# A change to a kernel

A Trainium2 kernel in raw Bass. Each change is traced through the code before it is run; then its result is given, and at the end why.

## The inputs

From the reference program:

~~~python
kernel_name = 'mk_gnn_resnorm_d4_gnn_r64_47b4f7'
~~~

The reference program's inputs, by name, type and shape:

~~~text
x: float32 [50000, 128]
src: int32 [25000]
dst: int32 [25000]
edge_attr_128: float32 [25000, 128]
edge_type_10: int32 [25000]
L0_gnn_relation_weights: float32 [10, 128, 128]
L0_gnn_relation_bias: float32 [10, 128]
L0_gnn_w_self: float32 [128, 128]
L0_gnn_b_self: float32 [128]
L0_gnn_ln_gamma: float32 [128]
L0_gnn_ln_beta: float32 [128]
L1_gnn_W: float32 [128, 128]
L1_gnn_b: float32 [128]
L2_gnn_mlp_w1: float32 [256, 64]
L2_gnn_mlp_b1: float32 [64]
L2_gnn_mlp_w2: float32 [64, 1]
L2_gnn_mlp_b2: float32 [1]
L2_gnn_conv_w: float32 [128, 128]
L2_gnn_conv_b: float32 [128]
L3_gnn_question_emb: float32 [128]
~~~

## The kernel

This version passes the check below. Parts that the changes do not touch are left out, as marked.

~~~python
import concourse.bass as bass
from concourse import mybir
from contextlib import ExitStack
def gnn_kernel(nc, x, src, dst, edge_attr, edge_type, rel_w, rel_b, w_self, b_self, ln_g, ln_b,
               w1, b1, mlp_w1, mlp_b1, mlp_w2, mlp_b2, conv_w, conv_b, q_emb, out):
    f32, i32, bf16 = mybir.dt.float32, mybir.dt.int32, mybir.dt.bfloat16
    ALU, ACT, AX = mybir.AluOpType, mybir.ActivationFunctionType, mybir.AxisListType
    N, D = x.shape
    W = D + 1
    E = src.shape[0]
    R = rel_w.shape[0]
    H = mlp_w1.shape[1]
# ... lines 13 to 18 stand in the diff
    EP, EC, EB = 125, E // 125, 8
    NB = EC // EB
    MC, MG = 128, 4
    MB = MG * MC
    NMB = -(-E // MB)
# ... lines 24 to 29 left out
    PARTS = 3
# ... lines 31 to 33 left out
    with ctx:
        scope = [ctx]
        def sb(name, shape, dt=f32):
            return scope[0].enter_context(nc.sbuf_tensor(name, shape, dt))
        def sem(name):
            return ctx.enter_context(nc.semaphore(name))
        def dram(name, rows, cols, dt=f32):
            return nc.dram_tensor(name, (rows, cols), dt, kind="Internal").ap()
        msg0 = dram("msg0", E + GE, D)
        rec = dram("rec", E + GE, 4, i32)
        dst_row = dram("dst_row", 1, E + GE)
# ... lines 45 to 48 left out
        x2w = dram("x2w", NPAD, W)
        x3 = dram("x3", NPAD, D)
        h1 = dram("h1", NPAD, D)
        extra = dram("extra", NPAD + P, D)
# ... lines 53 to 60 stand in the diff
        eps_col = sb("eps_col", [P, 1])
        zero_pad = sb("zero_pad", [P, K * D])
        rec_pad = sb("rec_pad", [P, K, 4], i32)
# ... lines 64 to 72 left out
        mw1 = sb("mw1", [D, 2, H])
# ... lines 74 to 83 left out
        typ_n = sb("typ_n", [EP, EC], i32)
        dstf = sb("dstf", [EP, EC])
        typf = sb("typf", [EP, EC])
# ... lines 87 to 98 stand in the diff
        ew_n, wc_n, ws_n = ssq, dotq, nrm
# ... lines 100 to 111 left out
        rec_tab = sb("rec_tab", [P, NG, K, 4], i32)
        drel_tab = sb("drel_tab", [P, NG, K])
        ew16 = sb("ew16", [P, 4, K, PARTS + 1], bf16)
        node_id = sb("node_id", [P, NG, J])
        stage_ctx = ctx.enter_context(ExitStack())
        scope[0] = stage_ctx
        CB = 11
        cmp_t = sb("cmp_t", [EP, CB, EC])
# ... lines 120 to 128 left out
        rel_1h = sb("rel_1h", [PARTS * R, 2, MB], bf16)
# ... lines 130 to 141 left out
        xa = sb("xa", [P, RING, J, D])
# ... lines 143 to 149 stand in the diff
        mva = sb("mva", [P, 4, J, 2])
# ... lines 151 to 170 left out
        sT = sb("sT", [P, 2, J, GE])
        xdT = sb("xdT", [D, 2, GE])
# ... lines 173 to 175 left out
        dst_bc = sb("dst_bc", [P, RING, GE])
        extra_deg = xb[:, :, :, :].rearrange("p a j d -> p (a j d)")[:, 0:NG * J * 2].rearrange("p (g j t) -> p g j t", j=J, t=2)
        xe = sT[:, :, :, :].rearrange("p a j e -> p (a j e)").rearrange("p (u j d) -> p u j d", j=J, d=D)
# ... lines 179 to 187 stand in the diff
            def at(self, p, g, k=None):
                return ((g + self.passes.index(p) * NG) * self.per) + (self.per if k is None else k)
# ... lines 190 to 192 left out
        dve_own = sem("dve_own")
# ... lines 194 to 196 left out
        count_sums = sem("count_sums")
        wsT_steps = sem("wsT_steps")
        e0_ready = sem("e0_ready")
# ... lines 200 to 204 left out
        pads_out = sem("pads_out")
        rec_out = sem("rec_out")
# ... lines 207 to 215 left out
        msg_Z = sem("msg_Z")
        msg_act = sem("msg_act")
# ... lines 218 to 224 stand in the diff
        table_ready = sem("table_ready")
# ... lines 226 to 253 left out
        xe_in = [sem(f"xe_in{i}") for i in range(4)]
        nums_out = sem("nums_out")
        deg_in = sem("deg_in")
# ... lines 257 to 263 stand in the diff
        T_done = PerGroup("T_done", (0, 1, 2, 4))
# ... lines 265 to 287 left out
        hp_done = PerGroup("hp_done", (2,))
# ... lines 289 to 298 left out
        def uses(u, ring):
            return (NG - u + ring - 1) // ring
        def run_steps(eng, stages):
            top = NG - 1 + max(lag for lag, _ in stages)
            for s in range(top + 1):
                for lag, stage in stages:
                    if 0 <= s - lag < NG:
                        stage(s - lag, (s - lag) % RING, (s - lag) // RING)
# ... lines 307 to 313 left out
        def cut(g, size):
            return slice(g * size, (g + 1) * size) if isinstance(g, int) else bass.ds(g * size, size)
        def early(g, k):
            return isinstance(g, int) and g < k
        PASS = [dict(gather=None, a=x, b=None, out=x1),
# ... lines 319 to 324 left out
        A_PASSES = [p for p, ps in enumerate(PASS) if ps["a"] is not None]
        G_PASSES = [p for p, ps in enumerate(PASS) if ps["gather"] is not None]
        O_PASSES = [p for p, ps in enumerate(PASS) if ps["out"] is not None]
# ... lines 328 to 342 stand in the diff
        def store_of(eng, p):
            def stage(g, u, n):
                eng.wait_ge(o_done.sem, o_done.at(p, g))
                rows = flat(o, u % 4)
                if p == len(PASS) - 1 and isinstance(g, int) and g == NG - 1:
                    r0 = g * GN
# ... lines 349 to 367 stand in the diff
            return r[:, u % 4, :, :]
        def cell(table, g, j, t=None):
            if t is None:
                return table[:, g, j:j + 1] if isinstance(g, int) else table[:, bass.ds(g, 1), j]
            return table[:, g, j, t:t + 1] if isinstance(g, int) else table[:, bass.ds(g, 1), j, t]
# ... lines 373 to 387 left out
        def _(sp):
# ... lines 389 to 425 left out
            def attr_load(i):
                if i >= AR:
                    sp.wait_ge(attr_mul, i - AR + 1)
                    sp.wait_ge(attr_sq, i - AR + 1)
                for lo, hi in ((0, 112), (112, EP)):
                    sp.dma_start(attr[lo:hi, i % AR, :], attr_v[lo:hi, cut(i, EB * D)]).then_inc(attr_in[i % AR], 16)
            def type_load(b):
                if b >= 2:
                    sp.wait_ge(msg_sel, b - 1)
                sp.dma_start(typ_bc[:, b % 2, :], typ16[0:1, cut(b, MB)].to_broadcast((P, MB))).then_inc(typ_in[b % 2], 16)
            sp.wait_ge(typ_out, 32)
# ... lines 437 to 444 stand in the diff
                    sp.wait_ge(rec_done, 1)
# ... lines 446 to 461 stand in the diff
                with sp.Fori(0, (NPAD + P) // P // K) as i:
                    sp.dma_start(extra.rearrange("(p r) d -> p (r d)", p=P)[:, cut(i, K * D)], zero_pad[:, :]).then_inc(cleared, 16)
                sp.wait_ge(cleared, (PRE.index(p) + 1) * 16 * ((NPAD + P) // P // K))
# ... lines 465 to 470 left out
                if p == 0:
                    with sp.Fori(0, EC) as c:
                        sp.wait_ge(chunk_go, start_of(0, c))
                        sp.sem_inc(started, 1)
                        sp.dma_start(rows_s, msg0[0:E, :].rearrange("(p c) d -> p (c d)", p=EP)[:, cut(c, D)]).then_inc(one_msg, 16)
                sp.wait_ge(extra_ready, PRE.index(p) + 1)
# ... lines 477 to 480 left out
            for p, ps in enumerate(PASS):
                if p == 3:
                    continue
# ... lines 484 to 520 stand in the diff
                        run_steps(sp, stores + [(4, load_extra), (0, load)])
# ... lines 522 to 532 stand in the diff
                    if ps["out"] is not None:
                        sp.wait_ge(stored[q], 16 * (O_PASSES.index(p) + 1) * uses(q, 4) + tail)
                sp.sem_inc(table_ready, 1)
        @block.gpsimd
        def _(pool):
# ... lines 538 to 547 left out
            nc.gpsimd.memset(ones_col[:, :], 1.0)
# ... lines 549 to 557 stand in the diff
            nc.gpsimd.affine_select(out=half_ident[:, :], in_=half_ident[:, :], compare_op=ALU.not_equal, fill=0.5, base=0,
                                    pattern=[[-1, P]], channel_multiplier=1)
            nc.gpsimd.affine_select(out=ident[:, :], in_=ident[:, :], compare_op=ALU.not_equal, fill=1.0, base=0,
                                    pattern=[[-1, P]], channel_multiplier=1).then_inc(consts, 1)
# ... lines 562 to 568 left out
            def attr_times_q(i):
                pool.wait_ge(attr_in[i % AR], (i // AR) * 32 + 32)
                if i >= AR:
                    pool.wait_ge(sum_used, i - AR + 1)
                nc.gpsimd.tensor_tensor(out=prod[:, i % AR, :].rearrange("p (c d) -> p c d", d=D),
                                        in0=attr[:, i % AR, :].rearrange("p (c d) -> p c d", d=D),
                                        in1=qb[0:EP, :].unsqueeze(1).to_broadcast((EP, EB, D)), op=ALU.mult).then_inc(attr_mul, 1)
            pool.wait_ge(weights_in, 16 * NW)
# ... lines 577 to 584 stand in the diff
                pool.wait_ge(clear_done, PRE.index(p) + 1)
                if p == 0:
                    nc.gpsimd.memset(lower, 1.0).then_inc(lower_made, 1)
                    pool.wait_ge(lower_made, 1)
                    nc.gpsimd.affine_select(out=lower, in_=lower, compare_op=ALU.is_gt, fill=0.0, base=0,
                                            pattern=[[-1, EP]], channel_multiplier=1).then_inc(lower_made, 1)
# ... lines 591 to 645 left out
        def _(act):
            def square(i):
                act.wait_ge(attr_in[i % AR], (i // AR) * 32 + 32)
                if i >= AR:
                    act.wait_ge(sum_used, i - AR + 1)
                nc.scalar.activation(prod2[:, i % AR, :], attr[:, i % AR, :], ACT.Square).then_inc(attr_sq, 1)
            def msg_copy(b):
                act.wait_ge(msg_Z, b + 1)
# ... lines 654 to 656 left out
            def msg_store(b):
                act.wait_ge(msg_act, b + 1)
                act.dma_start(msg0[cut(b, MB), :].rearrange("(c p) d -> p c d", p=MC), msum[:, b % 2, :, :]).then_inc(msg_out[b % 2], 16)
# ... lines 660 to 667 stand in the diff
                    nc.scalar.activation(qn[:, 1:2], qn[:, 0:1], ACT.Sqrt).then_inc(norm_steps, 1)
# ... lines 669 to 672 left out
            def walk():
                gT1, dT1, hh1, th1 = gT[:, 0, 0, 0:EP], gT[:, 1, 0, 0:EP], hh[:, 0, 0, 0:EP], th[0:EP, 0, 0:1]
                with act.Fori(0, EC) as c:
# ... lines 676 to 679 left out
                    nc.scalar.activation(hh1, bank[4][0:H, 0:EP], ACT.Gelu, bias=mb1[:, 0:1]).then_inc(one_hh, 1)
                    act.wait_ge(one_log, c + 1)
                    nc.scalar.activation(th1, bank[5][0:EP, 0:1], ACT.Tanh, scale=0.5, bias=mb2h[0:EP, 0:1]).then_inc(one_th, 1)
            def normed(p, source):
                def stage(g, u, n):
# ... lines 685 to 691 stand in the diff
                                                   scale=rsb[:, u % 4, j:j + 1], bias=nbb[:, u % 4, j:j + 1])
                    ins.then_inc(o_done.sem, 1)
                return stage
            def sd(p, var, to, m, done):
                def stage(g, u, n):
                    act.wait_ge(var.sem, var.at(p, g))
                    nc.scalar.activation(to[:, u % 4, :], m[:, u % 4, :, 1], ACT.Sqrt, bias=eps_col[:, 0:1]).then_inc(done.sem, 1)
# ... lines 699 to 753 left out
        def _(dve):
            chain = [0]
            def link(ins):
                chain[0] += 1
                ins.then_inc(dve_own, 1)
                dve.wait_ge(dve_own, chain[0])
# ... lines 760 to 801 left out
            def attr_sums(i):
                dve.wait_ge(attr_sq, i + 1)
                nc.vector.tensor_reduce(out=ssq[:, cut(i, EB)], in_=prod2[:, i % AR, :].rearrange("p (c d) -> p c d", d=D), axis=AX.X, op=ALU.add)
                dve.wait_ge(attr_mul, i + 1)
# ... lines 806 to 830 stand in the diff
                link(nc.vector.tensor_copy(flag_col[:, :], bank[5][0:EP, 0:1]))
            def edge_records():
# ... lines 833 to 839 left out
                link(nc.vector.tensor_scalar(dotq[:, :], dotq[:, :], qn[0:EP, 2:3], None, ALU.mult))
                nc.vector.tensor_copy(rec_n[:, :, 0], src_n[:, :])
                link(nc.vector.tensor_scalar(typf[:, :], dstf[:, :], 1.0, flag_col[:, 0:1], ALU.add, ALU.mult))
# ... lines 843 to 864 stand in the diff
            def walk(p):
                dve.wait_ge(clear_done, PRE.index(p) + 1)
# ... lines 867 to 919 left out
            def S_of(p, weight):
# ... lines 921 to 932 stand in the diff
# ... lines 933 to 949 left out
                def offset(self, g, u, n):
                    dve.wait_ge(self.rs_.sem, self.rs_.at(self.p, g))
                    nc.vector.scalar_tensor_tensor(out=self.nbt[:, u % 4, :], in0=self.m[:, u % 4, :, 0], scalar=-1.0,
                                                   in1=self.rst[:, u % 4, :], op0=ALU.mult, op1=ALU.mult).then_inc(self.nb_.sem, 1)
# ... lines 954 to 959 stand in the diff
                            (9, outer.offset), (4, inner.variance), (8, outer.variance)])
            def relu_sum(g, u, n):
                dve.wait_ge(H_done.sem, H_done.at(1, g))
                if not early(g, 4):
# ... lines 964 to 969 stand in the diff
            def sT_of(p, used):
                def stage(g, u, n):
                    dve.wait_ge(side_in[u], side_count(p, u, n))
# ... lines 973 to 981 stand in the diff
                dve.wait_ge(th_done.sem, th_done.at(2, g))
                nc.vector.tensor_scalar(ew16[:, u % 4, :, 0], th[:, u % 4, :], 0.5, 0.5, ALU.mult, ALU.add)
                nc.vector.tensor_scalar(col(ew_tab, g), th[:, u % 4, :], 0.5, 0.5, ALU.mult, ALU.add).then_inc(cut_done.sem, 1)
            def edge_rest(g, u, n):
                dve.wait_ge(cut_done.sem, cut_done.at(2, g, 1))
                nc.vector.tensor_tensor(out=ew_rest[:, u % 4, :], in0=col(ew_tab, g), in1=ew16[:, u % 4, :, 0], op=ALU.subtract).then_inc(cut_done.sem, 1)
# ... lines 988 to 998 left out
            def factors(g, u, n):
# ... lines 1000 to 1006 left out
                to = dinv_tab[:, g0:g + 1, :]
# ... lines 1008 to 1016 left out
                for step in range(NEWTON):
                    link(nc.vector.tensor_tensor(out=nt_a, in0=nt_y, in1=nt_y, op=ALU.mult))
                    link(nc.vector.scalar_tensor_tensor(out=nt_a, in0=nt_a, scalar=-0.5, in1=nt_d, op0=ALU.mult, op1=ALU.mult))
                    link(nc.vector.scalar_tensor_tensor(out=to if step == NEWTON - 1 else nt_y, in0=nt_a, scalar=1.5,
                                                        in1=nt_y, op0=ALU.add, op1=ALU.mult))
# ... lines 1022 to 1027 stand in the diff
                nc.vector.tensor_tensor(out=base_tab[:, :, 0:J], in0=base_tab[:, :, 0:J], in1=extra_deg[:, :, :, 0], op=ALU.add).then_inc(deg_all, 1)
# ... lines 1029 to 1040 left out
            def x2_sum(g, u, n):
# ... lines 1042 to 1044 left out
                nc.vector.tensor_tensor(out=flat(hx, u % 4), in0=bank[2 + u % 4][:, 0:J * D], in1=flat(xa, u), op=ALU.add).then_inc(sum_done.sem, 1)
            def edge_factor(g, u, n):
                dve.wait_ge(G_in[u], G_count(4, u, n))
# ... lines 1048 to 1053 stand in the diff
            walk_if_flagged(6)
            outer = norm_out(6, agg_done, lambda u: bj(u % 4))
            run_steps(dve, [(4, outer.inverse), (3, outer.sums), (0, S_of(6, simw_tab)), (4, outer.offset), (3, outer.variance)])
        @block.tensor
        def _(pe):
# ... lines 1059 to 1071 left out
            def msg_sums(b):
# ... lines 1073 to 1077 left out
                for c in range(MG):
                    to = bank[2 + b % 2][:, c * D:(c + 1) * D]
# ... lines 1080 to 1082 left out
                ins.then_inc(msg_Z, 1)
            for b in range(NMB):
# ... lines 1085 to 1093 stand in the diff
            pe.wait_ge(wsT_steps, 2)
            pe.wait_ge(e0_ready, 1)
# ... lines 1096 to 1119 left out
            def sums(p, with_extra):
                def stage(g, u, n):
# ... lines 1122 to 1128 left out
                    if with_extra:
                        pe.wait_ge(xe_in[u % 4], xe_count(p, u, n))
                    for j in range(J):
                        nc.tensor.matmul(bj(u % 4)[:, j, :], half_ident[:, :], xa[:, u, j, :], start=True, stop=False)
                        if with_extra:
                            nc.tensor.matmul(bj(u % 4)[:, j, :], ident[:, :], xe[:, u % 4, j, :], start=False, stop=False)
# ... lines 1135 to 1141 stand in the diff
                def stage(g, u, n):
                    pe.wait_ge(S_done.sem, S_done.at(p, g))
                    pe.wait_ge(xa_in[u], xa_count(p, u, n))
                    if p == 4:
                        pe.wait_ge(diag_done.sem, diag_done.at(4, g))
                    pe.wait_ge(G_in[u], G_count(p, u, n))
# ... lines 1148 to 1154 stand in the diff
                            nc.tensor.matmul(bj(u % 2)[:, j, :], xe[:, u % 4, j, :], ident[:, :], start=False, stop=False)
# ... lines 1156 to 1160 left out
            def flip(g, u, n):
                pe.wait_ge(xa_in[u], xa_count(0, u, n))
# ... lines 1163 to 1167 left out
            def self_and_messages(with_extra):
                def stage(g, u, n):
                    pe.wait_ge(Tc_done.sem, Tc_done.at(0, g))
                    pe.wait_ge(S_done.sem, S_done.at(0, g))
                    pe.wait_ge(side_in[u], side_count(0, u, n))
# ... lines 1173 to 1176 left out
                    if with_extra:
                        pe.wait_ge(xe_in[u % 4], xe_count(0, u, n))
                    for j in range(J):
# ... lines 1180 to 1187 stand in the diff
            def weighted(g, u, n):
# ... lines 1189 to 1203 left out
            def dst_rows(g, u, n):
                pe.wait_ge(sT_done.sem, sT_done.at(2, g))
# ... lines 1206 to 1213 stand in the diff
                pe.wait_ge(xdc_done.sem, xdc_done.at(2, g))
# ... lines 1215 to 1222 stand in the diff
                    pe.wait_ge(th_done.sem, th_done.at(2, g - 1))
# ... lines 1224 to 1226 left out
            def degree_sums(g, u, n):
# ... lines 1228 to 1230 left out
                for j in range(J):
# ... lines 1232 to 1242 stand in the diff
            run_steps(pe, [(8, degree_sums), (5, logits), (4, hidden), (3, dst_rows), (2, flip_sources)])
# ... lines 1244 to 1275 left out
~~~

## The check

Each version is built for the chip and then run in the instruction-level simulator with its race detector on. The run must end, and the outputs must be finite and agree with the reference within bounds. A version can fail by a data race, a semaphore race, a deadlock, NaN or inf, wrong values, a read of memory that it has not written, or a refusal by the build. The simulator fills memory that was never written with NaN and refuses most reads of bytes that still belong to an earlier tile.

## Change 1, to the kernel above

~~~diff
--- before.py
+++ after.py
@@ -13,6 +13,8 @@
     P, J, K = 128, 3, 2
     GN, GE = P * J, P * K
     NG = -(-N // GN)
+    BN, HP = GN // K, P // K
+    NBK = NG * K
     NPAD = NG * GN
     RING = 8
     LAST = N - (NG - 1) * GN
@@ -53,8 +55,9 @@
         node_num = dram("node_num", NPAD, 2)
         ident = sb("ident", [P, P])
         half_ident = sb("half_ident", [P, P])
-        node_iota = sb("node_iota", [P, J, P])
-        group_base = sb("group_base", [P, NG])
+        node_iota = sb("node_iota", [P, J, HP])
+        row_iota = sb("row_iota", [P, BN])
+        block_base = sb("block_base", [P, NBK])
         rel_id = sb("rel_id", [PARTS * R, 4])
         ones_row = sb("ones_row", [1, P])
         ones_col = sb("ones_col", [P, 1])
@@ -87,12 +90,12 @@
         dotq = sb("dotq", [EP, EC])
         ssq = sb("ssq", [EP, EC])
         rec_n = sb("rec_n", [EP, EC, 4], i32)
-        cnt = sb("cnt", [EP, NG + 1])
-        e0_row = sb("e0_row", [1, NG], i32)
+        cnt = sb("cnt", [EP, NBK + 1])
+        e0_row = sb("e0_row", [1, NBK], i32)
         nrm = sb("nrm", [EP, EC])
         next_n = sb("next_n", [EP, 1], i32)
         next_f = sb("next_f", [EP, 1])
-        size_row = sb("size_row", [1, NG + 1])
+        size_row = sb("size_row", [1, NBK + 1])
         flag_f = sb("flag_f", [1, 2])
         flag_i = sb("flag_i", [1, 1], i32)
         flag_col = sb("flag_col", [EP, 1])
@@ -143,7 +146,7 @@
         xb = sb("xb", [P, RING, J, D])
         G = sb("G", [P, RING, K, W])
         w4 = sb("w4", [P, RING, K])
-        S = sb("S", [P, RING, K, J, P])
+        S = sb("S", [P, RING, K, GN])
         yT = sb("yT", [P, 4, J, D])
         r = sb("r", [P, 4, J, D])
         st6a = sb("st6a", [P, 4, J, 6])
@@ -179,9 +182,13 @@
         bank = [ctx.enter_context(nc.psum_tensor(f"bank{i}", [P, 512], f32)) for i in range(8)]
         def bj(i):
             return bank[i][:, 0:J * D].rearrange("p (j d) -> p j d", j=J)
-        ATTR_AT = NG // CB + 4
-        REC_AT = ATTR_AT + NB
-        REC_STEP = -(-NG // (NMB - REC_AT - 2))
+        COUNTS = -(-NBK // CB)
+        SPREAD = NMB - 7
+        count_at = {c * (SPREAD - 1) // COUNTS: c for c in range(COUNTS)}
+        attr_at = {2 + i * (SPREAD - 1) // NB: i for i in range(NB)}
+        CNT_AT = SPREAD - 1
+        REC_AT = SPREAD + 3
+        assert len(count_at) == COUNTS and len(attr_at) == NB and REC_AT + 2 < NMB
         class PerGroup:
             def __init__(self, name, passes, per=1):
                 self.sem, self.passes, self.per = sem(name), passes, per
@@ -218,7 +225,6 @@
         msg_out = [sem(f"msg_out{i}") for i in range(2)]
         xa_in = [sem(f"xa_in{i}") for i in range(RING)]
         side_in = [sem(f"side_in{i}") for i in range(RING)]
-        rec_in = sem("rec_in")
         G_in = [sem(f"G_in{i}") for i in range(RING)]
         stored = [sem(f"stored{i}") for i in range(4)]
         started = sem("started")
@@ -257,7 +263,7 @@
         deg_all = sem("deg_all")
         col_ready = sem("col_ready")
         col_out = sem("col_out")
-        copied = [sem(f"copied{i}") for i in range(4)]
+        copied = [sem(f"copied{i}") for i in range(RING)]
         ALLP = (0, 1, 2, 4, 5, 6)
         S_done = PerGroup("S_done", ALLP)
         agg_done = PerGroup("agg_done", (5, 6))
@@ -328,15 +334,19 @@
         STORE_LAG = [12, 12, None, None, 12, None, None]
         G_USED = {1: T_done, 2: T_done, 4: T_done, 5: agg_done, 6: agg_done}
         DROW_PASSES = [2]
+        BY_TILE = (0, 2)
+        TILE_BLOCKS = ((1, 0, 2), (0, 0, 1), (2, 1, 2))
+        assert (J, K) == (3, 2)
+        assert LAST <= P
         BATCHES = -(-NG // RING)
         FREE = {0: (base_done, H_done), 1: (sum_done,), 2: (xd_done,), 4: (sum_done,), 5: (agg_done,), 6: (agg_done,)}
         def G_count(p, u, n):
             return (n + G_PASSES.index(p) * uses(u, RING)) * 16 * K + 16 * K
         def xa_count(p, u, n):
-            tail = 16 if u == (NG - 1) % RING and (p > 0 or (isinstance(n, int) and n == NG // RING)) else 0
-            return (n + A_PASSES.index(p) * uses(u, RING)) * 16 + 16 + tail
+            return (n + A_PASSES.index(p) * uses(u, RING)) * 16 + 16
         def side_count(p, u, n):
-            return (n + (0, 2, 6).index(p) * uses(u, RING)) * 16 + 16
+            before = {0: 0, 2: 4 * K // 2, 6: 4 * K // 2 + K}[p] * uses(u, RING)
+            return (before + (n + 1) * {0: 4 * K // 2, 2: K, 6: 1}[p]) * 16
         def stored_before(p, u, n):
             return (n * 2 + u // 4 + O_PASSES.index(p) * uses(u % 4, 4)) * 16
         full, rest = LAST // J, LAST % J
@@ -349,19 +359,29 @@
                     eng.dma_start(out[r0:r0 + full * J, :].rearrange("(p j) d -> p (j d)", j=J), rows[0:full, :]).then_inc(stored[u % 4], 16)
                     eng.dma_start(out[r0 + full * J:N, :].rearrange("(p j) d -> p (j d)", j=rest),
                                   rows[full:full + 1, 0:rest * D]).then_inc(stored[u % 4], 16)
+                elif p in BY_TILE:
+                    eng.dma_start(by_tile(PASS[p]["out"][cut(g, GN), :]), o[:, u % 4, :, :]).then_inc(stored[u % 4], 16)
                 else:
                     eng.dma_start(PASS[p]["out"][cut(g, GN), :].rearrange("(p j) d -> p (j d)", j=J), rows).then_inc(stored[u % 4], 16)
             return stage
         def flat(ring, u):
             return ring[:, u, :, :].rearrange("p j d -> p (j d)")
-        def flat_S(u, k):
-            return S[:, u, k, :, :].rearrange("p j n -> p (j n)")
+        def by_tile(rows):
+            return rows.rearrange("(j p) d -> p j d", p=P)
+        def tight_S(u, k):
+            return S[:, u, k, 0:BN].rearrange("p (j n) -> p j n", j=J)
+        def tile_S(u, k):
+            return S[:, u, k, 0:J * P].rearrange("p (j n) -> p j n", j=J)
+        def own_half(tiles, k):
+            return tiles[:, :, k * HP:(k + 1) * HP]
+        def row_S(u, k):
+            return S[:, u, k, 0:2 * P]
         def col(table, g):
             return table[:, g, :] if isinstance(g, int) else table[:, bass.ds(g, 1), :].rearrange("p a w -> p (a w)")
         def S16(u, k):
-            return S[:, u, k, :, :].rearrange("p j n -> p (j n)").bitcast(bf16)[:, 0:GN].rearrange("p (j n) -> p j n", j=J)
+            return S[:, u, k, :].bitcast(bf16)[:, 0:GN].rearrange("p (j n) -> p j n", j=J)
         def same_dst(u, k):
-            return S[:, u, k, :, :].rearrange("p j n -> p (j n)").bitcast(bf16)[:, GN:GN + GE]
+            return S[:, u, k, :].bitcast(bf16)[:, GN:GN + P]
         def bias_row(q):
             return bias16[:, q, :, :].rearrange("t j d -> t (j d)")
         def r_slot(u):
@@ -437,8 +457,8 @@
             type_load(0)
             type_load(1)
             for b in range(NMB):
-                if 0 <= b + 2 - ATTR_AT < NB:
-                    attr_load(b + 2 - ATTR_AT)
+                if b + 2 in attr_at:
+                    attr_load(attr_at[b + 2])
                 if b + 2 < NMB:
                     type_load(b + 2)
                 if b == REC_AT + 1:
@@ -446,16 +466,11 @@
                     sp.dma_start(rec[0:E, :].rearrange("(p c) d -> p (c d)", p=EP),
                                  rec_n[:, :, :].rearrange("p c d -> p (c d)")).then_inc(rec_out, 16)
                     sp.dma_start(dst_row[0, 0:E].rearrange("(p c) -> p c", p=EP), typf[:, :]).then_inc(rec_out, 16)
-                    sp.wait_ge(pads_out, 48)
-                    sp.wait_ge(e0_ready, 1)
-                    sp.wait_ge(rec_out, 32)
-                for g in range((b - REC_AT - 2) * REC_STEP, min((b - REC_AT - 1) * REC_STEP, NG)):
-                    if g >= 0:
-                        e0 = sp.value_load(e0_row[0:1, g:g + 1], min_val=0, max_val=E)
-                        sp.dma_start(rec_tab[:, g, :, :].rearrange("p k f -> p (k f)"),
-                                     rec[bass.ds(e0, GE), :].rearrange("(p k) f -> p (k f)", k=K)).then_inc(rec_in, 16)
             for q in range(2):
                 sp.wait_ge(msg_out[q], 16 * ((NMB - q + 1) // 2))
+            sp.wait_ge(rec_out, 32)
+            sp.wait_ge(pads_out, 48)
+            sp.wait_ge(e0_ready, 1)
             sp.wait_ge(flag_ready, 1)
             flag = flagged(sp)
             def walk(p):
@@ -484,37 +499,48 @@
                 if p in PRE:
                     with sp.If(flag > 0):
                         walk(p)
+                def extra_rows(p, g):
+                    rows = extra[cut(g, GN), :]
+                    return by_tile(rows) if p == 0 else rows.rearrange("(p j) d -> p (j d)", j=J)
                 def load_extra(g, u, n, p=p):
                     used = {0: H_done, 1: T_done, 4: T_done, 5: agg_done, 6: agg_done}[p]
                     if not early(g, 4):
                         sp.wait_ge(used.sem, used.at(p, g - 4))
                         sp.sem_inc(started, 1)
-                    sp.dma_start(xe[:, u % 4, :, :].rearrange("p j d -> p (j d)"),
-                                 extra[cut(g, GN), :].rearrange("(p j) d -> p (j d)", j=J)).then_inc(xe_in[u % 4], 16)
+                    sp.dma_start(xe[:, u % 4, :, :] if p == 0 else xe[:, u % 4, :, :].rearrange("p j d -> p (j d)"),
+                                 extra_rows(p, g)).then_inc(xe_in[u % 4], 16)
                 def load(g, u, n, p=p, ps=ps):
                     last = isinstance(g, int) and g == NG - 1
                     if not early(g, RING):
                         for used in FREE[p]:
                             sp.wait_ge(used.sem, used.at(p, g - RING))
                             sp.sem_inc(started, 1)
+                    if p == 2 and g % 2 and not early(g, RING):
+                        sp.wait_ge(copied[u], n * 16)
                     if p == 0 or p in DROW_PASSES:
-                        e0 = sp.value_load(e0_row[0:1, cut(g, 1)], min_val=0, max_val=E)
-                    if p == 0:
-                        sp.dma_start(G[:, u, :, 0:D], msg0[bass.ds(e0, GE), :].rearrange("(p k) d -> p k d", k=K)).then_inc(side_in[u], 16)
-                    if p in DROW_PASSES:
-                        sp.dma_start(dst_bc[:, u, :], dst_row[0:1, bass.ds(e0, GE)].to_broadcast((P, GE))).then_inc(side_in[u], 16)
+                        for k in range(K):
+                            e0 = sp.value_load(e0_row[0:1, cut(g * K + k, 1)], min_val=0, max_val=E)
+                            if p == 0:
+                                sp.dma_start(rec_tab[:, g, k, :], rec[bass.ds(e0, P), :]).then_inc(side_in[u], 16)
+                                sp.dma_start(G[:, u, k, 0:D], msg0[bass.ds(e0, P), :]).then_inc(side_in[u], 16)
+                            else:
+                                sp.dma_start(dst_bc[:, u, k * P:(k + 1) * P], dst_row[0:1, bass.ds(e0, P)].to_broadcast((P, P))).then_inc(side_in[u], 16)
                     if p == 0 and last:
-                        r0 = g * GN
-                        sp.dma_start(flat(xa, u)[0:full, :], x[r0:r0 + full * J, :].rearrange("(p j) d -> p (j d)", j=J)).then_inc(xa_in[u], 16)
-                        sp.dma_start(flat(xa, u)[full:full + 1, 0:rest * D],
-                                     x[r0 + full * J:N, :].rearrange("(p j) d -> p (j d)", j=rest)).then_inc(xa_in[u], 16)
+                        sp.dma_start(xa[0:LAST, u, 0, :], x[g * GN:N, :]).then_inc(xa_in[u], 16)
+                    elif p in BY_TILE:
+                        sp.dma_start(xa[:, u, :, :], by_tile(ps["a"][cut(g, GN), :])).then_inc(xa_in[u], 16)
                     elif ps["a"] is not None:
                         sp.dma_start(flat(xa, u), ps["a"][cut(g, GN), :].rearrange("(p j) d -> p (j d)", j=J)).then_inc(xa_in[u], 16)
                     if ps["b"] is not None:
                         sp.dma_start(flat(xb, u), ps["b"][cut(g, GN), :].rearrange("(p j) d -> p (j d)", j=J)).then_inc(side_in[u], 16)
+                def copy_rows(g, u, n):
+                    if g % 2:
+                        sp.wait_ge(xa_in[u], xa_count(2, u, n))
+                        sp.dma_start(by_tile(x2w[cut(g, GN), 0:D]), xa[:, u, :, :]).then_inc(copied[u], 16)
                 def store_twice(g, u, n):
                     store_of(sp, 1)(g, u, n)
-                    sp.dma_start(x2w[cut(g, GN), 0:D].rearrange("(p j) d -> p j d", j=J), o[:, u % 4, :, :]).then_inc(copied[u % 4], 16)
+                    if g % 2 == 0:
+                        sp.dma_start(x2w[cut(g, GN), 0:D].rearrange("(p j) d -> p j d", j=J), o[:, u % 4, :, :]).then_inc(copied[u % 4], 16)
                 stores = [(STORE_LAG[p], store_twice if p == 1 else store_of(sp, p))] if STORE_LAG[p] is not None else []
                 if p in XE_PASSES:
                     with sp.If(flag > 0):
@@ -522,11 +548,13 @@
                     with sp.Else():
                         run_steps(sp, [(0, load)] + stores)
                 else:
-                    run_steps(sp, [(0, load)])
+                    run_steps(sp, [(5, copy_rows), (0, load)])
                 if ps["out"] is None:
                     sp.wait_ge(dinv_ready, 1)
                     sp.wait_ge(col_out, 16 * J * BATCHES)
-                for q in range(4 if p == 1 else 0):
+                    for q in range(1, RING, 2):
+                        sp.wait_ge(copied[q], 16 * uses(q, RING))
+                for q in range(0, 4 if p == 1 else 0, 2):
                     sp.wait_ge(copied[q], 16 * uses(q, 4))
                 for q in range(4):
                     tail = 16 if p == len(PASS) - 1 and (NG - 1) % 4 == q else 0
@@ -549,9 +577,10 @@
             nc.gpsimd.memset(eps_col[:, :], EPS_LN)
             nc.gpsimd.memset(ew16[:, :, :, PARTS:PARTS + 1], 1.0)
             nc.gpsimd.memset(ones16[:, :], 1.0)
-            nc.gpsimd.iota(node_iota[:, :, :], pattern=[[1, J], [J, P]], base=0, channel_multiplier=0, allow_small_or_imprecise_dtypes=True)
-            nc.gpsimd.iota(group_base[:, :], pattern=[[GN, NG]], base=0, channel_multiplier=0, allow_small_or_imprecise_dtypes=True)
-            nc.gpsimd.iota(node_id[:, :, :], pattern=[[GN, NG], [1, J]], base=0, channel_multiplier=J, allow_small_or_imprecise_dtypes=True)
+            nc.gpsimd.iota(node_iota[:, :, :], pattern=[[1, J], [J, HP]], base=0, channel_multiplier=0, allow_small_or_imprecise_dtypes=True)
+            nc.gpsimd.iota(row_iota[:, :], pattern=[[1, BN]], base=0, channel_multiplier=0, allow_small_or_imprecise_dtypes=True)
+            nc.gpsimd.iota(block_base[:, :], pattern=[[BN, NBK]], base=0, channel_multiplier=0, allow_small_or_imprecise_dtypes=True)
+            nc.gpsimd.iota(node_id[:, :, :], pattern=[[GN, NG], [P, J]], base=0, channel_multiplier=1, allow_small_or_imprecise_dtypes=True)
             nc.gpsimd.iota(rel_id[:, 0:1], pattern=[[0, 1]], base=0, channel_multiplier=1, allow_small_or_imprecise_dtypes=True).then_inc(consts, 1)
             nc.gpsimd.memset(half_ident[:, :], 0.0).then_inc(consts, 1)
             pool.wait_ge(consts, 3)
@@ -577,8 +606,8 @@
             for b in range(NMB):
                 for c in range(MG):
                     msg_gather(b * MG + c)
-                if 0 <= b + 1 - ATTR_AT < NB:
-                    attr_times_q(b + 1 - ATTR_AT)
+                if b + 1 in attr_at:
+                    attr_times_q(attr_at[b + 1])
             pool.wait_ge(flag_ready, 1)
             flag = flagged(pool)
             def walk(p):
@@ -660,8 +689,8 @@
             act.wait_ge(wsT_steps, 1)
             nc.scalar.activation(w_selfT[:, :], bank[5][:, 0:D], ACT.Copy).then_inc(wsT_steps, 1)
             for b in range(NMB):
-                if 0 <= b + 1 - ATTR_AT < NB:
-                    square(b + 1 - ATTR_AT)
+                if b + 1 in attr_at:
+                    square(attr_at[b + 1])
                 if b == REC_AT:
                     act.wait_ge(norm_steps, 1)
                     nc.scalar.activation(nrm[:, :], ssq[:, :], ACT.Sqrt)
@@ -685,7 +714,7 @@
                     act.wait_ge(nb_done.sem, nb_done.at(p, g))
                     if not (p == 0 and early(g, 4)):
                         act.wait_ge(stored[u % 4], stored_before(p, u, n))
-                    if p == 1 and not early(g, 4):
+                    if p == 1 and g % 2 == 0 and not early(g, 4):
                         act.wait_ge(copied[u % 4], (n * 2 + u // 4) * 16)
                     for j in range(J):
                         ins = nc.scalar.activation(o[:, u % 4, j, :], source(u)[:, j, :], ACT.Identity,
@@ -806,25 +835,25 @@
                 nc.vector.tensor_reduce(out=dotq[:, cut(i, EB)], in_=prod[:, i % AR, :].rearrange("p (c d) -> p c d", d=D),
                                         axis=AX.X, op=ALU.add).then_inc(sum_used, 1)
             def count_edges(b0):
-                w = min(CB, NG - b0)
+                w = min(CB, NBK - b0)
                 link(nc.vector.tensor_tensor(out=cmp_t[:, 0:w, :], in0=dstf[:, :].unsqueeze(1).to_broadcast((EP, w, EC)),
-                                             in1=group_base[0:EP, b0:b0 + w].unsqueeze(2).to_broadcast((EP, w, EC)), op=ALU.is_lt))
+                                             in1=block_base[0:EP, b0:b0 + w].unsqueeze(2).to_broadcast((EP, w, EC)), op=ALU.is_lt))
                 link(nc.vector.tensor_reduce(out=cnt[:, b0:b0 + w], in_=cmp_t[:, 0:w, :], axis=AX.X, op=ALU.add))
             def count_unsorted():
                 nc.vector.tensor_copy(next_f[:, :], next_n[:, :])
                 link(nc.vector.tensor_tensor(out=cmp_t[:, 0, 0:EC - 1], in0=dstf[:, 1:EC], in1=dstf[:, 0:EC - 1], op=ALU.is_lt))
                 link(nc.vector.tensor_tensor(out=cmp_t[:, 0, EC - 1:EC], in0=next_f[:, :], in1=dstf[:, EC - 1:EC], op=ALU.is_lt))
-                link(nc.vector.tensor_reduce(out=cnt[:, NG:NG + 1], in_=cmp_t[:, 0, :], axis=AX.X, op=ALU.add))
+                link(nc.vector.tensor_reduce(out=cnt[:, NBK:NBK + 1], in_=cmp_t[:, 0, :], axis=AX.X, op=ALU.add))
                 dve.sem_inc(cnt_done, 1)
             def read_counts():
                 dve.wait_ge(count_sums, 1)
-                nc.vector.tensor_copy(e0_row[:, :], bank[4][0:1, 0:NG]).then_inc(e0_ready, 1)
-                link(nc.vector.tensor_copy(size_row[:, :], bank[4][0:1, 0:NG + 1]))
-                nc.vector.tensor_scalar(flag_f[:, 1:2], size_row[:, NG:NG + 1], 0.0, None, ALU.is_gt)
-                link(nc.vector.tensor_scalar(size_row[:, NG:NG + 1], size_row[:, NG:NG + 1], 0.0, float(E), ALU.mult, ALU.add))
-                link(nc.vector.tensor_tensor(out=cnt[0:1, 0:NG], in0=size_row[:, 1:NG + 1], in1=size_row[:, 0:NG], op=ALU.subtract))
-                link(nc.vector.tensor_reduce(out=flag_f[:, 0:1], in_=cnt[0:1, 0:NG], axis=AX.X, op=ALU.max))
-                link(nc.vector.tensor_scalar(flag_f[:, 0:1], flag_f[:, 0:1], float(GE), None, ALU.is_gt))
+                nc.vector.tensor_copy(e0_row[:, :], bank[4][0:1, 0:NBK]).then_inc(e0_ready, 1)
+                link(nc.vector.tensor_copy(size_row[:, :], bank[4][0:1, 0:NBK + 1]))
+                nc.vector.tensor_scalar(flag_f[:, 1:2], size_row[:, NBK:NBK + 1], 0.0, None, ALU.is_gt)
+                link(nc.vector.tensor_scalar(size_row[:, NBK:NBK + 1], size_row[:, NBK:NBK + 1], 0.0, float(E), ALU.mult, ALU.add))
+                link(nc.vector.tensor_tensor(out=cnt[0:1, 0:NBK], in0=size_row[:, 1:NBK + 1], in1=size_row[:, 0:NBK], op=ALU.subtract))
+                link(nc.vector.tensor_reduce(out=flag_f[:, 0:1], in_=cnt[0:1, 0:NBK], axis=AX.X, op=ALU.max))
+                link(nc.vector.tensor_scalar(flag_f[:, 0:1], flag_f[:, 0:1], float(P), None, ALU.is_gt))
                 link(nc.vector.tensor_tensor(out=flag_f[:, 0:1], in0=flag_f[:, 0:1], in1=flag_f[:, 1:2], op=ALU.max))
                 nc.vector.tensor_copy(flag_i[:, :], flag_f[:, 0:1]).then_inc(flag_ready, 1)
                 dve.wait_ge(count_sums, 2)
@@ -843,22 +872,18 @@
                 link(nc.vector.tensor_tensor(out=typf[:, :], in0=dstf[:, :], in1=typf[:, :], op=ALU.subtract))
                 nc.vector.tensor_copy(rec_n[:, :, 1].bitcast(f32), typf[:, :])
                 nc.vector.tensor_tensor(out=rec_n[:, :, 2].bitcast(f32), in0=dotq[:, :], in1=nrm[:, :], op=ALU.mult).then_inc(rec_done, 1)
-            count_starts = list(range(0, NG, CB))
             for b in range(NMB):
                 msg_masks(b)
-                if b < len(count_starts):
-                    count_edges(count_starts[b])
-                if b == len(count_starts):
+                if b in count_at:
+                    count_edges(count_at[b] * CB)
+                if b == CNT_AT:
                     count_unsorted()
-                if b == len(count_starts) + 2:
+                if b == CNT_AT + 2:
                     read_counts()
-                if 0 <= b - ATTR_AT < NB:
-                    attr_sums(b - ATTR_AT)
+                if b in attr_at:
+                    attr_sums(attr_at[b])
                 if b == REC_AT:
                     edge_records()
-            dve.wait_ge(rec_in, 16 * NG)
-            link(nc.vector.tensor_tensor(out=drel_tab[:, :, :], in0=rec_tab[:, :, :, 1].bitcast(f32),
-                                         in1=group_base[:, :].unsqueeze(2).to_broadcast((P, NG, K)), op=ALU.subtract))
             dve.wait_ge(flag_ready, 1)
             flag = flagged(dve)
             LINKS = 6
@@ -921,12 +946,18 @@
                 def stage(g, u, n):
                     if p == 5 and not early(g, RING):
                         dve.wait_ge(agg_done.sem, agg_done.at(5, g - RING))
+                    if p == 0:
+                        dve.wait_ge(side_in[u], side_count(0, u, n))
                     if p == 4:
                         dve.wait_ge(w_done.sem, w_done.at(4, g))
                     for k in range(K):
-                        to = S16(u, k) if p == 2 else S[:, u, k, :, :]
-                        w, op = (None, ALU.bypass) if weight is None else (cell(weight, u if p == 4 else g, k), ALU.mult)
-                        ins = nc.vector.tensor_scalar(to, node_iota[:, :, :], cell(drel_tab, g, k), w, ALU.is_equal, op)
+                        if p == 0:
+                            ins = nc.vector.tensor_scalar(row_S(u, k)[:, k * HP:k * HP + BN], iota_bank, block_base[:, g * K + k:g * K + k + 1],
+                                                          rec_tab[:, g, k, 1:2].bitcast(f32), ALU.add, ALU.is_equal)
+                        else:
+                            to = own_half(S16(u, k), k) if p == 2 else tight_S(u, k) if p in (1, 4) else own_half(tile_S(u, k), k)
+                            w, op = (None, ALU.bypass) if weight is None else (cell(weight, u if p == 4 else g, k), ALU.mult)
+                            ins = nc.vector.tensor_scalar(to, node_iota[:, :, :], cell(drel_tab, g, k), w, ALU.is_equal, op)
                     ins.then_inc(S_done.sem, 1)
                 return stage
             class Norm:
@@ -954,6 +985,11 @@
             def norm_out(p, ready, source):
                 return Norm(p, ready, source, st6b, mvb, sdb, rsb, nbb, bn_done, var_done, sd_done, rs_done, nb_done)
             walk_if_flagged(0)
+            iota_bank = bank[7][:, 0:BN]
+            for k in range(K):
+                other = (K - 1 - k) * BN
+                link(nc.vector.memset(S[:, :, k, other:other + HP], 0.0))
+            link(nc.vector.tensor_copy(bank[7][:, 0:BN], row_iota[:, :]))
             inner = Norm(0, H_done, lambda u: bj(2 + u % 4), st6a, mva, sda, rsa, nba, bn0_done, var0_done, sd0_done, rs0_done, nb0_done)
             outer = norm_out(0, mid_done, r_slot)
             run_steps(dve, [(5, inner.inverse), (9, outer.inverse), (4, inner.sums), (8, outer.sums), (1, S_of(0, None)), (5, inner.offset),
@@ -964,6 +1000,8 @@
                     dve.wait_ge(o_done.sem, o_done.at(1, g - 4))
                 nc.vector.scalar_tensor_tensor(out=flat(r, u % 4), in0=bank[2 + u % 2][:, 0:J * D], scalar=0.0,
                                                in1=flat(xa, u), op0=ALU.max, op1=ALU.add).then_inc(sum_done.sem, 1)
+            link(nc.vector.tensor_tensor(out=drel_tab[:, :, :], in0=rec_tab[:, :, :, 1].bitcast(f32),
+                                         in1=block_base[:, :].rearrange("p (g k) -> p g k", k=K), op=ALU.subtract))
             walk_if_flagged(1)
             outer = norm_out(1, sum_done, r_slot)
             run_steps(dve, [(5, outer.inverse), (4, outer.variance), (3, relu_sum), (0, S_of(1, None)), (5, outer.offset), (3, outer.sums)])
@@ -973,9 +1011,9 @@
                     if not early(g, 2):
                         dve.wait_ge(used.sem, used.at(p, g - 2))
                     for k in range(K):
-                        nc.vector.tensor_scalar(same_dst(u, k), dst_bc[:, u, :], rec_tab[:, g, k, 1:2].bitcast(f32), None, ALU.is_equal)
-                    for j in range(J):
-                        ins = nc.vector.tensor_scalar(sT[:, u % 2, j, :], dst_bc[:, u, :], cell(node_id, g, j), None, ALU.is_equal)
+                        nc.vector.tensor_scalar(same_dst(u, k), dst_bc[:, u, k * P:(k + 1) * P], rec_tab[:, g, k, 1:2].bitcast(f32), None, ALU.is_equal)
+                    for j, k0, k1 in TILE_BLOCKS:
+                        ins = nc.vector.tensor_scalar(sT[:, u % 2, j, k0 * P:k1 * P], dst_bc[:, u, k0 * P:k1 * P], cell(node_id, g, j), None, ALU.is_equal)
                     ins.then_inc(sT_done.sem, 1)
                 return stage
             def edge_weight(g, u, n):
@@ -1022,6 +1060,9 @@
                 nc.vector.tensor_tensor(out=ew_tab[:, g0:g + 1, :], in0=ew_tab[:, g0:g + 1, :], in1=to[:, :, J:J + K], op=ALU.mult)
                 nc.vector.tensor_tensor(out=dinv2_tab[:, g0:g + 1, :], in0=to[:, :, 0:J], in1=to[:, :, 0:J], op=ALU.mult).then_inc(col_ready, 1)
             link(nc.vector.memset(base_tab[:, :, :], 1.0))
+            for k in range(K):
+                unused = S[:, :, k, :].bitcast(bf16)[:, :, 0:GN].rearrange("p u (j n) -> p u j n", j=J)
+                link(nc.vector.memset(unused[:, :, :, (K - 1 - k) * HP:(K - k) * HP], 0.0))
             walk_if_flagged(2)
             with dve.If(flag > 0):
                 dve.wait_ge(deg_in, 16 * J)
@@ -1048,6 +1089,9 @@
                 nc.vector.tensor_tensor(out=w4[:, u, :], in0=ew_tab[:, g, :], in1=G[:, u, :, D], op=ALU.mult).then_inc(w_done.sem, 1)
             outer = norm_out(4, sum_done, lambda u: hx[:, u % 4, :, :])
             run_steps(dve, [(0, edge_factor), (7, outer.inverse), (6, outer.variance), (5, x2_sum), (1, S_of(4, w4)), (7, outer.offset), (5, outer.sums)])
+            for k in range(K):
+                unused = S[:, :, k, 0:J * P].rearrange("p u (j n) -> p u j n", j=J)
+                link(nc.vector.memset(unused[:, :, :, (K - 1 - k) * HP:(K - k) * HP], 0.0))
             walk_if_flagged(5)
             run_steps(dve, [(0, S_of(5, simw_tab))])
             dve.wait_ge(agg_done.sem, agg_done.at(5, NG - 1))
@@ -1085,9 +1129,9 @@
                 msg_flip(b)
                 if b:
                     msg_sums(b - 1)
-                if b == NG // CB + 3:
+                if b == CNT_AT + 2:
                     pe.wait_ge(cnt_done, 1)
-                    nc.tensor.matmul(bank[4][0:1, 0:NG + 1], ones_col[0:EP, :], cnt[:, :], start=True, stop=True).then_inc(count_sums, 1)
+                    nc.tensor.matmul(bank[4][0:1, 0:NBK + 1], ones_col[0:EP, :], cnt[:, :], start=True, stop=True).then_inc(count_sums, 1)
                     pe.wait_ge(flag_ready, 1)
                     nc.tensor.matmul(bank[5][0:EP, 0:1], ones_row[:, 0:EP], flag_f[:, 0:1], start=True, stop=True).then_inc(count_sums, 1)
             msg_sums(NMB - 1)
@@ -1135,7 +1179,7 @@
                         if p == 6:
                             nc.tensor.matmul(bj(u % 4)[:, j, :], ident[:, :], xb[:, u, j, :], start=False, stop=False)
                         for k in range(K):
-                            ins = nc.tensor.matmul(bj(u % 4)[:, j, :], S[:, u, k, j, :], G[:, u, k, 0:D], start=False, stop=(k == K - 1))
+                            ins = nc.tensor.matmul(bj(u % 4)[:, j, :], tile_S(u, k)[:, j, :], G[:, u, k, 0:D], start=False, stop=(k == K - 1))
                     ins.then_inc(agg_done.sem, 1)
                 return stage
             def sums_flipped(p, with_extra):
@@ -1148,7 +1192,7 @@
                     if not early(g, 2):
                         pe.wait_ge(Tc_done.sem, Tc_done.at(p, g - 2))
                     for k in range(K):
-                        nc.tensor.matmul(bank[u % 2][:, 0:GN], G[:, u, k, 0:D], flat_S(u, k), start=(k == 0), stop=False)
+                        nc.tensor.matmul(own_half(bj(u % 2), k), G[:, u, k, 0:D], tight_S(u, k), start=True, stop=False)
                     if with_extra:
                         pe.wait_ge(xe_in[u % 4], xe_count(p, u, n))
                         for j in range(J):
@@ -1180,8 +1224,10 @@
                         if with_extra:
                             nc.tensor.matmul(bj(2 + u % 4)[:, j, :], ident[:, :], xe[:, u % 4, j, :], start=False, stop=False)
                         nc.tensor.matmul(bj(2 + u % 4)[:, j, :], yT[:, u % 4, j, :], w_selfT[:, :], start=False, stop=False)
-                        for k in range(K):
-                            ins = nc.tensor.matmul(bj(2 + u % 4)[:, j, :], S[:, u, k, j, :], G[:, u, k, 0:D], start=False, stop=(j == J - 1 and k == K - 1))
+                    for j, k0, k1 in TILE_BLOCKS:
+                        for k in range(k0, k1):
+                            ins = nc.tensor.matmul(bj(2 + u % 4)[:, j, :], row_S(u, k)[:, (j - k) * P:(j - k + 1) * P], G[:, u, k, 0:D],
+                                                   start=False, stop=(j == J - 1))
                     ins.then_inc(H_done.sem, 1)
                 return stage
             run_pass(0, lambda extra_: [(1, flip), (3, self_and_messages(extra_))])
@@ -1206,8 +1252,8 @@
                 pe.wait_ge(xa_in[u], xa_count(2, u, n))
                 if not early(g, 1):
                     pe.wait_ge(xdc_done.sem, xdc_done.at(2, g - 1))
-                for j in range(J):
-                    ins = nc.tensor.matmul(bank[3][:, 0:GE], xa[:, u, j, :], sT[:, u % 2, j, :], start=(j == 0), stop=(j == J - 1))
+                for j, k0, k1 in TILE_BLOCKS:
+                    ins = nc.tensor.matmul(bank[3][:, k0 * P:k1 * P], xa[:, u, j, :], sT[:, u % 2, j, k0 * P:k1 * P], start=(j == 1), stop=(j != 1))
                 ins.then_inc(xd_done.sem, 1)
             def hidden(g, u, n):
                 pe.wait_ge(Tc_done.sem, Tc_done.at(2, g))
@@ -1215,8 +1261,7 @@
                 if not early(g, 1):
                     pe.wait_ge(hh_done.sem, hh_done.at(2, g - 1))
                 nc.tensor.matmul(bank[4][0:H, 0:GE], mw1[:, 0, :], flat(gT, u % 4), start=True, stop=False)
-                nc.tensor.matmul(bank[4][0:H, 0:GE].rearrange("h (k p) -> h k p", k=K), mw1[:, 1, :],
-                                 xdT[:, u % 2, :].rearrange("d (p k) -> d k p", k=K), start=False, stop=True).then_inc(hp_done.sem, 1)
+                nc.tensor.matmul(bank[4][0:H, 0:GE], mw1[:, 1, :], xdT[:, u % 2, :], start=False, stop=True).then_inc(hp_done.sem, 1)
             def logits(g, u, n):
                 pe.wait_ge(hh_done.sem, hh_done.at(2, g))
                 if not early(g, 1):
@@ -1232,11 +1277,9 @@
                     for k in range(K):
                         w = PARTS + 1
                         ins = nc.tensor.matmul(bank[1 + u % 2][:, w * j:w * (j + 1)], S16(u, k)[:, j, :], ew16[:, u % 4, k, :], start=(k == 0), stop=(k == K - 1))
-                for k2 in range(K):
-                    for k in range(K):
-                        w = PARTS + 1
-                        ins = nc.tensor.matmul(bank[1 + u % 2][:, w * (J + k2):w * (J + k2 + 1)], same_dst(u, k).rearrange("p (e k) -> p k e", k=K)[:, k2, :],
-                                               ew16[:, u % 4, k, :], start=(k == 0), stop=(k == K - 1))
+                for k in range(K):
+                    w = PARTS + 1
+                    ins = nc.tensor.matmul(bank[1 + u % 2][:, w * (J + k):w * (J + k + 1)], same_dst(u, k), ew16[:, u % 4, k, :], start=True, stop=True)
                 ins.then_inc(dg_done.sem, 1)
             with pe.If(flag > 0):
                 walk(2)
~~~

### Trace

1. Inventory, in diff order.
   - Constants BN=192, HP=64, NBK=2·NG. `group_base` becomes `block_base`, `row_iota` is new, and `cnt`, `e0_row`, `size_row` widen. S becomes `[P, RING, K, GN]`.
   - Counting and attribute work is respread over `b` (`count_at`, `attr_at`, `CNT_AT`, `REC_AT`). `rec_in` goes and `copied` grows to 8.
   - `xa_count` and `side_count` change, and S views are added (`tight_S`, `tile_S`, `row_S`, `own_half`).
   - SP: `rec_tab` is loaded in pass 0, passes 0 and 2 go by tile, and `copy_rows` is new.
   - DVE: new S builders, a `bank[7]` iota, zero memsets, and `drel_tab` moved after pass 0.
   - PE: new operands in `sums`, `sums_flipped`, pass 0 messages, `dst_rows`, `hidden` and `degree_sums`.

2. Schedule. Keys of `attr_at` start at 2, so SP at b=0 issues `attr_load(0)`, Pool and ACT work on it at b=1, and DVE sums at b=2. The last key is at most SPREAD, below `REC_AT` = SPREAD+3. The last count key is below SPREAD-1 = `CNT_AT`. PE's matmul and DVE's `read_counts()` both sit at `CNT_AT + 2`, and PE waits `cnt_done`, raised two trips earlier. No cycle appears in the printed lines.

3. Is `rec_tab` read before it is written? SP now waits `rec_out` 32, `pads_out` 48 and `e0_ready` before any pass 0 load. Per group it issues four DMAs on `side_in[u]`. For n=0 the target is 64, and for n=1 it is 128. S_of(0) waits exactly that. The next load of slot u waits `H_done` of g-8, which follows PE's wait and DVE's `S_done`, so no early increment fills a count. Pass 2 starts at 4·uses and adds two per trip; pass 6 starts at 6·uses and adds one. The counts agree.

4. `drel_tab` is computed after pass 0 on DVE, which has by then waited every `side_in` target. Its first use is S_of(1). It is `link`ed, so the read follows completion.

5. Pass 0 S layout. Block k is written to columns k·64 .. k·64+192: k=0 fills 0–191, k=1 fills 64–255. The memset clears 192–255 for k=0 and 0–63 for k=1. Tile 1 reads 128:256 of k=0 and 0:128 of k=1. Row 192+r of the group lies at column 64+r, which is 128+64+r in tile 1. Placement is right and every read column is written.

6. Is `bank[7]` legal and free? `tensor_scalar` takes one PSUM tensor and two fp32 `[P,1]` scalars, which VectorE allows. Printed pass 0 lines use banks 2–5 for H. The banks of `flip` and `msg_flip` are left out, so nothing is decided there.

7. Does the early memset of all S slots hit staging data? `rec_in`'s wait went with its block, and DVE goes from its message loop and `flag_ready` to the memset. Whether S shares bytes with `stage_ctx` tensors is in lines left out. It stays open and carries no verdict.

8. `copied`. Even g in pass 1 increments `copied[0]` or `copied[2]`, and ACT waits g//4 increments for even g. Odd g in pass 2 uses `copied[1,3,5,7]`; the reload of `xa[u]` waits n·16. Final waits match `uses`. The two uses are on disjoint semaphores.

9. The last group in pass 0 loads one tile, and `assert LAST <= P` covers it. The other tiles keep bytes from g-8 and feed padding rows only.

10. `dst_rows`: order j = 1, 0, 2 with `start=(j == 1)`. The single start spans columns 0–255, and later matmuls accumulate onto halves. The placement of the `start` is correct. `hidden` now takes `xdT` in (k p) order, matching `gT`. `degree_sums` finishes each column group before the next start, so later clears harm nothing.

11. Pass 2 and pass 5 memsets clear the opposite 64-column halves, which `own_half` never writes. Each is `link`ed, and DVE has by then consumed the prior pass's last sums, so PE's reads of S are done.

12. `sums_flipped`, passes 1 and 4. Before: `bank[u % 2][:, 0:GN]`, `start=(k == 0)`, so k=0 covered all 384 columns and k=1 added. Now: `nc.tensor.matmul(own_half(bj(u % 2), k), G[:, u, k, 0:D], tight_S(u, k), start=True, stop=False)`. The k=0 output takes columns 0–63 of each 128-wide j, and k=1 takes 64–127. Both lie in one bank and cover all D partitions (D is 128, since bj's d axis holds two halves of 64).

13. Does the second start harm the first? The Trainium skill's PSUM page says `first_mm` clears the written bits of the whole 2 KiB bank on the quadrants touched, whatever columns are written. So k=1 clears k=0's bits and leaves its data. Does anything accumulate later? Both matmuls carry `stop=False`. With extras, `xe` against `ident` follows with `start=False`. The stage also waits `xa_in`, and in pass 4 `diag_done`, so a closing accumulation of `xa` is implied in lines 1156–1160, which are left out and, being unchanged, continued the former group.

14. Run for g=0, u=0 on bank 0. After k=0, the first-half columns hold messages with bits set. After k=1, the second half is written with bits set and the first-half bits are clear. A closing `start=False` matmul over j then overwrites columns 0–63 of each j and adds on 64–127. Nodes of block 0 in every group lose their neighbour sum in pass 1, and likewise in pass 4. The numbers stay finite. A `start` on k=0 alone would have left k=1's bits clear and overwritten correctly, so the new flag is the sole cause.

15. Ranking. The step 13 fault occurs on every schedule and follows from the bank-wide clear; the lost sum depends on the unseen closing matmul, which `stop=False` and the `xa_in` wait imply. Steps 6 and 7 are only open possibilities. The forecast is finite wrong values from the doubled start in `sums_flipped`.

Verdict before the run: it gives wrong values (chance of passing: 30 in 100).

### Result

The version failed with a data race.

~~~text
RaceCondition: Single-core race (core 0)
WRITE(S) without proper synchronization with prior op WRITE(rel_1h) which is DVE instruction #680, but this WRITE is only synchronized with DVE instructions through #668.
Prior Instruction I-39196 : DVE TensorScalarPtr wait:S[msg_Z]>=47 out=[dt.bfloat16@rel_1h_set:[[1024, 30], [1, 512]]] in=[dt.bfloat16@typ_bc_set:[[1024, 30], [1, 512]], dt.float32@rel_id_set:[[4, 30], [1, 1]]] op0=AluOpType.is_equal reverse0=False op1=AluOpType.bypass reverse1=False apply_transpose=False is_tensor_scalar_addr=False is_scalar_tensor_tensor=False is_tensor_tensor_scan=False negate_second_output=False 
Current Instruction I-39275 : DVE Memset out=[dt.float32@S_set+192:[[6144, 128], [768, 8], [1, 64]]] mode=Const constant=0  update:S[dve_own]++1
~~~

## Why change 1 failed

Another version passed the same check. Against the failing version:

~~~diff
--- before.py
+++ after.py
@@ -986,6 +986,7 @@
                 return Norm(p, ready, source, st6b, mvb, sdb, rsb, nbb, bn_done, var_done, sd_done, rs_done, nb_done)
             walk_if_flagged(0)
             iota_bank = bank[7][:, 0:BN]
+            dve.wait_ge(msg_Z, NMB)
             for k in range(K):
                 other = (K - 1 - k) * BN
                 link(nc.vector.memset(S[:, :, k, other:other + HP], 0.0))
@@ -1192,7 +1193,7 @@
                     if not early(g, 2):
                         pe.wait_ge(Tc_done.sem, Tc_done.at(p, g - 2))
                     for k in range(K):
-                        nc.tensor.matmul(own_half(bj(u % 2), k), G[:, u, k, 0:D], tight_S(u, k), start=True, stop=False)
+                        nc.tensor.matmul(own_half(bj(u % 2), k), G[:, u, k, 0:D], tight_S(u, k), start=(k == 0), stop=False)
                     if with_extra:
                         pe.wait_ge(xe_in[u % 4], xe_count(p, u, n))
                         for j in range(J):
@@ -1253,7 +1254,7 @@
                 if not early(g, 1):
                     pe.wait_ge(xdc_done.sem, xdc_done.at(2, g - 1))
                 for j, k0, k1 in TILE_BLOCKS:
-                    ins = nc.tensor.matmul(bank[3][:, k0 * P:k1 * P], xa[:, u, j, :], sT[:, u % 2, j, k0 * P:k1 * P], start=(j == 1), stop=(j != 1))
+                    ins = nc.tensor.matmul(bank[3][:, k0 * P:k1 * P], xa[:, u, j, :], sT[:, u % 2, j, k0 * P:k1 * P], start=(j == 1), stop=(j == J - 1))
                 ins.then_inc(xd_done.sem, 1)
             def hidden(g, u, n):
                 pe.wait_ge(Tc_done.sem, Tc_done.at(2, g))
~~~

The message names two DVE writes. One is a mask write into `rel_1h_set` that waits `S[msg_Z]>=47`; the other is a Memset at `S_set+192`. That offset and `[768, 8], [1, 64]` match the new `nc.vector.memset(S[:, :, k, other:other + HP], 0.0)` at k=0: other = 192, 2·384 = 768, eight slots, 64 columns. `rel_1h` is made under `stage_ctx`, and the report shows that S reuses its bytes.

DVE leaves its message loop, passes `flag_ready`, which it raises itself, and issues the memset. The message counts the memset as synchronized with DVE only through #668, while the mask is #680. The rule that decides, that DVE program order alone does not order two DVE writes, comes from the message.

In the older kernel, S was first written by S_of(0), one slot per step, after the `link`ed write of `drel_tab` that followed `dve.wait_ge(rec_in, 16 * NG)`. The `dve_own` wait of that `link` came after every mask in DVE's order, so it put the masks before S; the change moved that line behind pass 0. From the step of `inner.sums`, `H_done` also put later slots behind PE's message work.

`dve.wait_ge(msg_Z, NMB)` holds the memset until PE has finished every message batch. Those batches consume the masks, so the masks are written by then. The version with this wait passed, and its other two edits change only a `start` and a `stop` flag of later matmuls, which do not order the memset. A chip could likely suffer from the unreported side: PE's `msg_sums(NMB - 1)` may still be reading the masks when the zeros land. For the named pair itself, harm is unclear.

The trace in hindsight. Step 7 asked the right question, "Does the early memset of all S slots hit staging data?", noted that the `rec_in` wait was gone, then closed with "carries no verdict". The printed code supported more: `rel_1h` is allocated after `scope[0] = stage_ctx`, an ExitStack whose evident use is to release staging bytes for later tensors. Outside the flagged walk, the only printed DVE wait between the last `msg_masks(b)` and the memset is on `flag_ready`, which DVE raised at `CNT_AT + 2`; none is for `msg_sums(NMB - 1)`.

Step 3 followed `side_in` but missed what it also gives: SP waits `msg_out` before any pass 0 load, so S_of(0) is behind the messages, and the memset, issued before it, is not. That contrast was visible. Step 4 was right about the reads of `drel_tab`, but missed that moving its `link`ed write took away the one `dve_own` wait between the masks and the first write of S.

Steps 12 to 15 ranked the doubled start first. That fault would be met only in pass 1, after this race. By the PSUM page's bank-wide clear it is likely real, but not run. The passing version does not have it: it uses `start=(k == 0)`, under which k=1 overwrites columns whose bits are clear.

To carry over. When a change adds an up-front clear of a buffer allocated after a staging scope, and removes or moves a wait before it, check that the clear itself waits for the last writer and reader of the staging tensors, not only that the later loop does.
